# A change to a kernel

A Trainium2 kernel in Tile. Each change is traced through the code before it is run; then its result is given, and at the end why.

## The inputs

From the reference program:

~~~python
kernel_name = 'mk_gnn_resnorm_d1_gnn_128_8f17db'
def setup_inputs(seed: int = 0):
    np.random.seed(seed)
    _w = jnp.asarray
    def _rec_inputs():
        import jax
        import jax.numpy as jnp
        _gk = jax.random.key(seed)
        x = -0.0008691 + 1 * jax.random.normal(jax.random.fold_in(_gk, 1), (50000, 128), jnp.float32)
        _s = jax.random.randint(jax.random.fold_in(_gk, 2), (800000,), 0, 50000, jnp.int32)
        _d = jax.random.randint(jax.random.fold_in(_gk, 3), (800000,), 0, 50000, jnp.int32)
        _loop = jnp.arange(50000, dtype=jnp.int32)
        src = jnp.concatenate([_s, _d, _loop])
        dst = jnp.concatenate([_d, _s, _loop])
        _o = jnp.argsort(dst, stable=True)
        src = src[_o]
        dst = dst[_o]
        edge_type_2 = jax.random.randint(jax.random.fold_in(_gk, 12), (1650000,), 0, 2, jnp.int32)
        return x, src, dst, edge_type_2
    x, src, dst, edge_type_2 = _rec_inputs()
    def _L0_gnn_setup():
        import jax, jax.numpy as jnp
        import numpy as np
        IN_DIM = 128
        OUT_DIM = 128
        N_NODES = 10000
        N_EDGES = 640000
        key = jax.random.key(seed)
        ks = jax.random.split(key, 9)
        X = jax.random.normal(ks[0], (N_NODES, IN_DIM), dtype=jnp.float32)
        edge_index = jax.random.randint(ks[1], (2, N_EDGES), 0, N_NODES, dtype=jnp.int64)
        edge_types = jax.random.randint(ks[2], (N_EDGES,), 0, 2, dtype=jnp.int64)
        s = 1.0 / np.sqrt(IN_DIM)
        W_data = jax.random.uniform(ks[3], (OUT_DIM, IN_DIM), minval=-s, maxval=s, dtype=jnp.float32)
        b_data = jax.random.uniform(ks[4], (OUT_DIM,), minval=-s, maxval=s, dtype=jnp.float32)
        W_control = jax.random.uniform(ks[5], (OUT_DIM, IN_DIM), minval=-s, maxval=s, dtype=jnp.float32)
        b_control = jax.random.uniform(ks[6], (OUT_DIM,), minval=-s, maxval=s, dtype=jnp.float32)
        W_self = jax.random.uniform(ks[7], (OUT_DIM, IN_DIM), minval=-s, maxval=s, dtype=jnp.float32)
        b_self = jax.random.uniform(ks[8], (OUT_DIM,), minval=-s, maxval=s, dtype=jnp.float32)
        return {'X': X, 'edge_index': edge_index, 'edge_types': edge_types, 'W_data': W_data, 'b_data': b_data, 'W_control': W_control, 'b_control': b_control, 'W_self': W_self, 'b_self': b_self}
    _L0_gnn_all = _L0_gnn_setup()
    _L0_gnn_in = {k: v for k, v in _L0_gnn_all.items() if k in ('W_data', 'b_data', 'W_control', 'b_control', 'W_self', 'b_self', )}
    del _L0_gnn_all
    return {
        "x": x,
        "src": src,
        "dst": dst,
        "edge_type_2": edge_type_2,
        "L0_gnn_W_data": _L0_gnn_in["W_data"],
        "L0_gnn_b_data": _L0_gnn_in["b_data"],
        "L0_gnn_W_control": _L0_gnn_in["W_control"],
        "L0_gnn_b_control": _L0_gnn_in["b_control"],
        "L0_gnn_W_self": _L0_gnn_in["W_self"],
        "L0_gnn_b_self": _L0_gnn_in["b_self"],
    }
~~~

## The kernel

This version passes the check below. Parts that the changes do not touch are left out, as marked.

~~~python
import numpy as np
from contextlib import ExitStack
from itertools import zip_longest
import concourse.bacc as bacc
import concourse.bass as bass
import concourse.tile as tile
from concourse import mybir
from concourse._compat import with_exitstack
from concourse.bass_utils import run_bass_kernel_spmd
from concourse.masks import make_identity
F32 = mybir.dt.float32
BF16 = mybir.dt.bfloat16
# ... lines 13 to 23 left out
E = 1650000
P = 128
# ... lines 26 to 28 left out
R = 12
W = 60
Q = 2
PASS = 6
B = 112
C = R * Q
F = 46
LATE = 10
FX = LATE + F
TURNS = (12, 12)
S = sum(TURNS)
# ... lines 40 to 42 left out
R1 = R + 1
C1 = Q * R1
SIZES = [P] * R
SIZE = sum(SIZES)
CE = Q * SIZE
BE = CE + Q * (F + S)
NBLK = 2 + (E + LATE - CE) // BE
REST = E + LATE - CE - (NBLK - 2) * BE
REST_ROWS = [min(n, max(0, REST - q * SIZE - sum(SIZES[:r]))) for q in range(Q) for r, n in enumerate(SIZES)]
RCH = sum(n > 0 for n in REST_ROWS)
assert len(SIZES) == R and sum(REST_ROWS) == REST
GB = 10
GROUPS = -(-NBLK // GB)
GC = GB * C1
AHEAD = 2
SLOTS = 10
RAHEAD = 5
LOOP = 2048.0
# ... lines 61 to 63 left out
NCH = CPP * P
# ... lines 65 to 72 left out
TBL = GROUPS * GB
GS = GB * Q
PAD = 16
SPAN = 8
WIDE = SPAN * B
WG = -(-NBLK // SPAN)
CLAMPED = "it was clamped to this"
def plain(b):
    return b == 0 or b >= NBLK - 1
def row_bcast(ap, n=P):
    return bass.AP(tensor=ap.tensor, offset=ap.offset, ap=[[0, n], *ap.ap])
def straight(ctx, tc, c, x, x_t, edges_t, edges_f, src_x, dst_first, first_p, out):
    nc = tc.nc
# ... lines 86 to 97 stand in the diff
    idx0 = keep.tile([P, C1], I32, name="idx0")
    nc.sync.dma_start(idx0, edges_t[:, :C1])
# ... lines 100 to 110 stand in the diff
    nc.gpsimd.affine_select(out=below, in_=ones_b, pattern=[[1, P]], compare_op=ALU.is_gt, fill=0.0,
                            base=0, channel_multiplier=-1)
    nc.vector.tensor_copy(num_ps, num)
    rank_no = keep.tile([P, FX], F32, name="rank_no")
    nc.vector.tensor_scalar(rank_no, num[:, :FX], -LOOP - LATE, None, op0=ALU.add)
    nc.vector.tensor_copy(rank_no_ps, rank_no)
    node_no = keep.tile([Q * FX, 2 * P], F32, name="node_no")
    nc.gpsimd.iota(node_no, pattern=[[1, 2 * P]], base=1, channel_multiplier=0,
                   allow_small_or_imprecise_dtypes=True)
    to_row = keep.tile([P, 2, P], BF16, name="to_row")
    nc.vector.memset(to_row, 0.0)
    for t in range(2):
        nc.vector.memset(to_row[:, t, t:t + 1], 1.0)
    bias = keep.tile([3, D], F32, name="bias")
    for i, b in enumerate((c["b_data"], c["b_ctrl"], c["b_self"])):
        nc.scalar.dma_start(bias[i:i + 1, :], row_bcast(b, 1))
    ones_f = keep.tile([P, 1], F32, name="ones_f")
    nc.vector.memset(ones_f, 1.0)
    runs = keep.tile([P, 4, PAD + GS + 1], F32, name="runs")
    nc.vector.memset(runs, 0.0)
    fills_f = keep.tile([P, 1], F32, name="fills_f")
    nc.vector.memset(fills_f, float(F))
    last_f = keep.tile([P, 1], F32, name="last_f")
    nc.vector.memset(last_f, float(COLS - 1))
    row_of = keep.tile([GB, 2, GB], BF16, name="row_of")
# ... lines 136 to 141 stand in the diff
    most = keep.tile([P, GROUPS], F32, name="most")
    one_g = {}
    def load_edges(g):
        t = eds.tile([1, GB * X], I32, name="one_g")
        nc.sync.dma_start(t, src_x[None, g * GB * X:(g + 1) * GB * X])
        one_g[g] = t
        t = eds.tile([P, 3, GB, C1], I32, name="sdt", bufs=1)
        nc.sync.dma_start(t.rearrange("p m b c -> p (m b c)"), edges_t[:, g * 3 * GC:(g + 1) * 3 * GC])
        f = eds.tile([GB, 3, Q * FX], I32, name="sdt_f", bufs=1)
        nc.sync.dma_start(f.rearrange("b m f -> b (m f)"), edges_f[g * GB:(g + 1) * GB, :])
        loads[g] = {n: t[:, m] for m, n in enumerate("sdt")} | {n + "f": f[:, m] for m, n in enumerate("sdt")}
# ... lines 153 to 159 left out
    nc.vector.memset(base[:, NBLK - 1:, :], float(N - B))
    before = keep.tile([P, BL, 1], F32, name="before")
    nc.vector.tensor_scalar(before, base, -1.0, None, op0=ALU.add)
    begin = keep.tile([P, BL, Q], F32, name="begin")
    nc.vector.tensor_tensor(begin, first_i, base.to_broadcast([P, BL, Q]), op=ALU.subtract)
    nc.vector.tensor_scalar(begin, begin, 0.0, float(B - W), op0=ALU.max, op1=ALU.min)
    two_p = keep.tile([GB, 2, Q * GROUPS], I32, name="two_p")
    nc.sync.dma_start(two_p, first_p.rearrange("b (m g) -> b m g", m=2))
    base_p = keep.tile([GB, Q * GROUPS], F32, name="base_p")
    nc.vector.tensor_scalar(base_p, two_p[:, 1, :], 0.0, float(N - B), op0=ALU.max, op1=ALU.min)
    begin_p = keep.tile([GB, Q * GROUPS], F32, name="begin_p")
    nc.vector.tensor_tensor(begin_p, two_p[:, 0, :], base_p, op=ALU.subtract)
    nc.vector.tensor_scalar(begin_p, begin_p, 0.0, float(B - W), op0=ALU.max, op1=ALU.min)
    nc.vector.tensor_tensor(begin_p, begin_p, base_p, op=ALU.add)
    nc.vector.tensor_tensor(begin, begin, base.to_broadcast([P, BL, Q]), op=ALU.add)
# ... lines 175 to 180 left out
    shift = keep.tile([1, NBLK], F32, name="shift")
    def block_numbers():
        nc.vector.memset(bases_f, float(N - B))
        nc.vector.tensor_copy(bases_f[:, :NBLK], base[0:1, :NBLK, 0])
        nc.vector.tensor_scalar(wide, first_of_span[:, :, 0:1].to_broadcast([1, WG, SPAN]), float(N - WIDE), None, op0=ALU.min)
        nc.vector.tensor_tensor(within, first_of_span, wide, op=ALU.subtract)
        nc.vector.tensor_tensor(at_i[:, :NBLK, :Q], begin[0:1, :NBLK, :], base[0:1, :NBLK].to_broadcast([1, NBLK, Q]),
                                op=ALU.subtract)
        nc.vector.tensor_scalar(at_i[:, :, 3], within.rearrange("o w s -> o (w s)"), 0.0, float(WIDE - B), op0=ALU.max, op1=ALU.min)
        nc.vector.tensor_scalar(base_i[:, :, 0], wide[:, :, 0], 4.0, None, op0=ALU.mult)
        nc.vector.tensor_scalar(base_i[:, :, 1:1 + SPAN], first_of_span, float(ROW), None, op0=ALU.mult)
        nc.vector.memset(shift, 0.0)
        nc.vector.tensor_tensor(shift[:, 1:], base[0:1, 1:NBLK, 0], base[0:1, :NBLK - 1, 0], op=ALU.subtract)
        nc.vector.tensor_scalar(at_i[:, :NBLK, 2], shift, 0.0, float(B), op0=ALU.max, op1=ALU.min)
# ... lines 195 to 201 left out
    def columns_of(d, t, first, name):
        nz = eds.tile(list(d.shape), F32, name="nz" + name, bufs=1)
        one = ones_f[:d.shape[0], :, None] if len(d.shape) == 3 else ones_f[:d.shape[0], :]
        nc.vector.scalar_tensor_tensor(nz, t, 0.0, one.to_broadcast(list(d.shape)), op0=ALU.not_equal, op1=ALU.mult)
        rel = eds.tile(list(d.shape), F32, name="rel" + name, bufs=1)
        for r, a, f in first(rel, d):
            nc.vector.tensor_tensor(r, a, f, op=ALU.subtract)
        col = eds.tile(list(d.shape), F32, name="col" + name, bufs=1 if name else 2)
        nc.vector.scalar_tensor_tensor(col, nz, float(W), rel, op0=ALU.mult, op1=ALU.add)
        return col, rel, nz
    def check(d, rel, at, name):
        chk = eds.tile(list(d.shape), F32, name="chk" + name, bufs=1)
        nc.vector.scalar_tensor_tensor(chk, d, float(DST_PAD), rel, op0=ALU.is_lt, op1=ALU.mult)
        axes = AX.XY if len(d.shape) == 3 else AX.X
        nc.vector.tensor_reduce(at[0], chk, axes, ALU.min)
        nc.vector.tensor_reduce(at[1], chk, axes, ALU.max)
    def packed(src, col):
        lim = eds.tile(list(col.shape), F32, name="lim", bufs=1)
        nc.vector.scalar_tensor_tensor(lim, col, 0.0, last_f[:, :, None].to_broadcast(list(col.shape)),
                                       op0=ALU.max, op1=ALU.min)
# ... lines 222 to 227 stand in the diff
        steps = "p b (q r) -> p b q r"
        def first_of(rel, d):
            yield (rel.rearrange(steps, r=R1), d.rearrange(steps, r=R1),
                   first[:, :, :, None].to_broadcast([P, GB, Q, R1]))
        def first_of_f(rel, d):
# ... lines 233 to 248 stand in the diff
        check(a["df"], rel_f, [stats[:GB, 1, m, g:g + 1] for m in range(2)], "_f")
        v = packed(a["s"], col)
        v_f = eds.tile([GB, 3, Q * FX], BF16, name="v_f")
        hi = eds.tile([GB, Q * FX], I32, name="hi", bufs=1)
        nc.vector.tensor_single_scalar(hi, a["sf"], COLS.bit_length() - 1, op=ALU.logical_shift_right)
        with nc.allow_low_precision(reason="whole numbers below 256 times a power of two"):
            nc.vector.scalar_tensor_tensor(v_f[:, 0, :], col_f, 0.0, last_f[:GB].to_broadcast([GB, Q * FX]),
                                           op0=ALU.max, op1=ALU.min)
            nc.vector.scalar_tensor_tensor(v_f[:, 1, :], hi, -float(COLS), a["sf"], op0=ALU.mult, op1=ALU.add)
            nc.vector.scalar_tensor_tensor(v_f[:, 2, :], v_f[:, 1, :], -1.0, a["sf"], op0=ALU.mult, op1=ALU.add)
        cb = eds.tile([P, GB, C1], F32, name="cb")
# ... lines 260 to 267 stand in the diff
        nc.vector.scalar_tensor_tensor(up[:, 0, PAD + 1:], rank[:, :, R], -1.0, fills_f.to_broadcast([P, GS]),
                                       op0=ALU.mult, op1=ALU.add)
        if g == 0:
            nc.vector.memset(up[:, 0, PAD:PAD + 1 + at], 0.0)
        else:
            nc.vector.tensor_tensor(up[:, 0, PAD:PAD + 1], late_g[g - 1][:, GS:], late_g[g - 1][:, GS:], op=ALU.max)
        by, i = 1, 0
        while by <= GS:
            nc.vector.tensor_tensor(up[:, 1 - i, PAD:], up[:, i, PAD:], up[:, i, PAD - by:PAD + GS + 1 - by], op=ALU.add)
            by, i = 2 * by, 1 - i
        total = up[:, i, PAD:]
        least, by, i = up[:, i, :], 1, 0
        while by <= GS:
            nc.vector.tensor_tensor(low[:, i, PAD:], least[:, PAD:], least[:, PAD - by:PAD + GS + 1 - by], op=ALU.min)
            least, by, i = low[:, i, :], 2 * by, 1 - i
        late = eds.tile([P, GS + 1], F32, name="late")
# ... lines 284 to 286 left out
            nc.vector.tensor_reduce(most[:, g:g + 1], late[:, at + 1:n + 1], AX.X, ALU.max)
        else:
            nc.vector.memset(most[:, g:g + 1], 0.0)
        of_step = rk.rearrange("p b (q r) -> p (b q) r", r=R1)
        nc.vector.tensor_tensor(of_step, of_step, late[:, :GS, None].to_broadcast([P, GS, R1]), op=ALU.subtract)
        stay = eds.tile([P, GB, C1], F32, name="stay")
        nc.vector.scalar_tensor_tensor(stay, rk, F - LOOP, v, op0=ALU.is_ge, op1=ALU.mult)
        col_g[g], rk_g[g], stay_g[g], cb_g[g], vp_g[g] = col, rk, stay, cb, v_f
        if g == GROUPS - 1:
            idxs[NBLK - 1] = a["s"][:, NBLK - 1 - g * GB, :]
    def spread(b):
# ... lines 298 to 312 stand in the diff
                                rank_no_ps[:, None, :].to_broadcast([P, C1, FX]), op=ALU.is_equal)
        new = fil.tile([P, C1, FX], F32, name="new", bufs=1)
        nc.vector.tensor_tensor(new.rearrange("p (q r) f -> p q r f", r=R1), m.rearrange("p (q r) f -> p q r f", r=R1),
                                vf.rearrange("p (q f) -> p q f", f=FX)[:, :, None, :].to_broadcast([P, Q, R1, FX]),
                                op=ALU.mult)
        v = fil.tile([P, C1], F32, name="v_new")
        nc.vector.tensor_reduce(v, new, AX.X, ALU.add)
        vi = fil.tile([P, C1], I32, name="vi")
        nc.vector.tensor_tensor(vi, v, stay_g[g][:, i, :], op=ALU.add)
        idx = fil.tile([P, C1], I32, name="idx", bufs=RAHEAD + 2)
        nc.vector.tensor_single_scalar(idx, vi, COLS.bit_length() - 1, op=ALU.logical_shift_right)
        nc.vector.scalar_tensor_tensor(col_g[g][:, i, :], idx, -float(COLS), vi, op0=ALU.mult, op1=ALU.add)
        idxs[b] = idx
        old = fil.tile([P, C1, FX], F32, name="old", bufs=1)
        nc.vector.tensor_tensor(old, m, cb[:, :, None].to_broadcast([P, C1, FX]), op=ALU.mult)
        by = fil.tile([P, Q, FX], BF16, name="by")
        with nc.allow_low_precision(reason="whole numbers below 256, one of them not 0"):
            nc.vector.tensor_reduce(by, old.rearrange("p (q r) f -> p q f r", r=R1), AX.X, ALU.add)
        bys[b] = by
    def left_out_columns(b):
        if not plain(b):
            pc = sums_at[b % 2]
            nc.tensor.matmul(pc, bys.pop(b).rearrange("p q f -> p (q f)"), ones_b[:, 0:1], start=True, stop=True)
            pcs[b] = pc
    def left_out_matrix(b):
        if not plain(b):
            z = fil.tile([Q * FX, 2, P], BF16, name="z", bufs=RAHEAD + 1)
            at = fil.tile([Q * FX, 1], F32, name="at")
            nc.vector.tensor_copy(at, pcs.pop(b))
            nc.vector.tensor_scalar(z.rearrange("p t n -> p (t n)"), node_no, at, None, op0=ALU.is_equal)
            zs[b] = z
    def left_out_numbers(b):
        if not plain(b):
            z = zs.pop(b)
            pl = ps_l.tile([P, 3, P], F32, name="pl")
            nc.tensor.matmul(pl[:, :2, :].rearrange("p t n -> p (t n)"), ones_b[:Q * FX, :],
                             z.rearrange("p t n -> p (t n)"), start=True, stop=True)
            for t in range(2):
                nc.tensor.matmul(pl[:, 2, :], to_row[:Q * FX, t, :], z[:, t, :], start=t == 0, stop=t == 1)
            pls[b] = pl
    def left_out_rows(b):
        if not plain(b):
            rows = pls[b][:, :2, :B]
            nc.vector.tensor_tensor(rows, rows, xTs[b][:, None, :].to_broadcast([P, 2, B]), op=ALU.mult)
    def chunks_of(b, q):
        n = RCH if b == NBLK - 1 else C if b < NBLK else 0
        return range(q * R, max(q * R, min((q + 1) * R, n)))
    def column(k):
        return k // R * R1 + k % R
    def steps_of(b):
        return [q for q in range(Q) if len(chunks_of(b, q))]
    def passes_of(b):
        of = 2 if b == NBLK - 1 else PASS
        for p in range(C // of):
            q = p * of // R
            yield q, [k for k in chunks_of(b, q) if k // of == p]
# ... lines 369 to 371 left out
    x_t_bytes = x_t.bitcast(U8)
    out_bytes = out.rearrange("n d -> (n d)").bitcast(U8)
    wides, places = {}, {}
    def window(b):
        if b % SPAN:
            return
        n = min(SPAN, NBLK - b)
        w = b // SPAN
        _, regs = nc.values_load_multi_w_load_instructions(
            base_i[0:1, w, :1 + n], engines=[SP], min_val=0, max_val=(N - B) * ROW,
            skip_runtime_bounds_check_because=CLAMPED)
# ... lines 383 to 389 stand in the diff
        _, regs = nc.values_load_multi_w_load_instructions(
            at_i[0:1, b, :], engines=[DVE], min_val=0, max_val=WIDE - B, skip_runtime_bounds_check_because=CLAMPED)
        tops = [B - W] * Q + [B, WIDE - B]
        places[b] = [nc.s_assert_within(r, 0, top, skip_runtime_bounds_check_because=CLAMPED)
                     for r, top in zip(regs, tops)]
        xT = stp.tile([P, B], F32, name="xT", bufs=5)
        nc.vector.tensor_copy(xT, wides[b // SPAN][:, bass.ds(places[b][3], B)])
        xTs[b] = xT
    def onehot(b):
        g, i = divmod(b, GB)
        oh = ohp.tile([P, C1, 2 * W], F32, name="oh")
        nc.vector.tensor_tensor(oh, col_g[g][:, i, :, None].to_broadcast([P, C1, 2 * W]),
                                num_ps[:, None, :].to_broadcast([P, C1, 2 * W]), op=ALU.is_equal)
        ohs[b] = oh
    def counts(b):
        cnt = ohp.tile([P, Q, 2 * W], BF16, name="cnt")
        with nc.allow_low_precision(reason="whole numbers up to R1"):
            nc.vector.tensor_reduce(cnt, ohs[b].rearrange("p (q r) w -> p q w r", r=R1), AX.X, ALU.add)
        cnts[b] = cnt
    ROW_SLOTS = AHEAD + 2
# ... lines 410 to 412 left out
    def offsets(b):
        if not plain(b):
            g, i = divmod(b, GB)
            ats[b] = stp.tile([1, X], I32, name="at_x", bufs=AHEAD + 2)
            nc.vector.tensor_scalar(ats[b], one_g[g][:, i * X:(i + 1) * X], float(ROW), None, op0=ALU.mult)
    def part_of(n, part):
        return -(-n * part // (4 * LOADS)) * 4 if part < LOADS else n
    def single_rows(b, part):
        if part == 0:
            ys[b] = stp.tile([S, Q, D], F32, name="yx", bufs=ROW_SLOTS)
# ... lines 423 to 430 left out
        for pair in zip_longest(*both):
            for dma, sem, q, k, at, row in filter(None, pair):
                copy = dma.dma_start(ys[b][at + k:at + k + 1, q, :].bitcast(U8), x_bytes[:, bass.ds(row, ROW)])
                copy.then_inc(sem, 16)
                tc.no_tile_sem_insts.add(copy.ins.name)
# ... lines 436 to 445 left out
    def gathers(b, ks):
# ... lines 447 to 449 left out
        for k in ks:
            r = REST_ROWS[k] if b == NBLK - 1 else SIZES[k % R]
# ... lines 452 to 455 left out
            tc.no_tile_sem_insts.add(copy.ins.name)
            tc.add_to_no_dep_group(f"rows{b}_{ks[0]}", copy.ins)
        seen[i] += 16 * len(ks)
        wait = nc.tensor.wait_ge(landed[i], seen[i])
        tc.declare_fence(wait.ins, group=f"rows{b}_{ks[0]}")
        return y
    def products(b, q, ks):
        y = gathers(b, ks)
        of_step = chunks_of(b, q)
        if ks[0] == of_step[0]:
            accs[b, q] = ps.tile([P, 3, W], F32, name="acc")
        acc = accs[b, q]
        for k in ks:
            r = REST_ROWS[k] if b == NBLK - 1 else SIZES[k % R]
            nc.tensor.matmul(acc[:, :2, :].rearrange("p t w -> p (t w)"), y[:r, k % PASS, :], ohs[b][:r, column(k), :],
                             start=k == of_step[0], stop=plain(b) and k == of_step[-1])
        if ks[-1] == of_step[-1]:
            if not plain(b):
                if q == 0:
                    rows_fetched(b)
                nc.tensor.matmul(acc[:, :2, :].rearrange("p t w -> p (t w)"), ys[b][:, q, :],
                                 ohs[b][:S, q * R1 + R, :], start=False, stop=True)
            for t in range(2):
                nc.tensor.matmul(acc[:, 2, :], to_row[:, t, :], cnts[b][:, q, t * W:(t + 1) * W],
                                 start=t == 0, stop=t == 1)
    def add(b, q):
        part = sums[b % RING][:, :, bass.ds(places[b][q], W)]
        nc.vector.tensor_tensor(part, accs.pop((b, q)), part, op=ALU.add)
    def begin_sums(b):
        part = sums[b % RING][:, :, :B]
        if b == 0:
            return
        old = sums[(b - 1) % RING][:, :, bass.ds(places[b][2], B)]
        if plain(b):
            nc.vector.tensor_copy(part, old)
        else:
            nc.vector.tensor_tensor(part, pls.pop(b)[:, :, :B], old, op=ALU.add)
    def own_part(b):
        both = ps_o.tile([B, 2, D], F32, name="po")
        po, xT = both[:, 0, :], xTs.pop(b)
        nc.tensor.transpose(both[:, 1, :], xT, c["ident"])
        nc.tensor.matmul(po, xT, c["wselfT"], start=True, stop=False)
        pos[b] = both
    def layer(b):
        if b not in pos:
            own_part(b)
        a = sums[b % RING]
        po = pos[b][:, 0, :]
        nc.tensor.matmul(po, a[0:3, 2, :B], bias, start=False, stop=False)
        for t in range(2):
            nc.tensor.matmul(po, a[:, t, :B], c["wmsgT"][:, t * D:(t + 1) * D], start=False, stop=t == 1)
    def moments(b):
        h = stp.tile([B, D], F32, name="h", bufs=4)
        po = pos.pop(b)
        nc.vector.tensor_copy(h, po[:, 1, :])
        nc.vector.scalar_tensor_tensor(h, po[:, 0, :], 0.0, h, op0=ALU.max, op1=ALU.add)
        st = stp.tile([B, 6], F32, name="st")
        nc.vector.bn_stats(st, h)
        bs = together(b)
        if b == bs[0]:
            mvs[b] = stp.tile([B, 2, 2], F32, name="mv")
        mv = mvs[bs[0]][:, b - bs[0], :]
        nc.vector.bn_aggr(mv, st)
        hs[b] = h
    def together(b):
        return range(b, b + 1) if b == NBLK - 1 else range(b // 2 * 2, min(b // 2 * 2 + 2, NBLK - 1))
    def pair(b):
        return together(b) if b == together(b)[-1] else ()
    def root(bs):
        sd = stp.tile([B, 2], F32, name="sd")
        nc.scalar.activation(sd[:, :len(bs)], mvs[bs[0]][:, :len(bs), 1], AF.Sqrt, bias=c["eps"][:B, :])
        sds[bs[0]] = sd
    def store(bs):
        mv = mvs.pop(bs[0])
        rstd = stp.tile([B, 2], F32, name="rstd")
        nc.vector.reciprocal(rstd[:, :len(bs)], sds.pop(bs[0])[:, :len(bs)])
        for i, b in enumerate(bs):
            o = stp.tile([B, D], F32, name="o", bufs=4)
            nc.vector.tensor_scalar(o, hs.pop(b), mv[:, i, 0:1], rstd[:, i:i + 1], op0=ALU.subtract, op1=ALU.mult)
            os_[b] = o
    def store_rows(b):
        rows = out_bytes[bass.ds(bases.pop(b), B * ROW)].rearrange("(p e) -> p e", e=ROW)
        nc.sync.dma_start(rows, os_.pop(b).bitcast(U8))
    def find_bad():
# ... lines 540 to 549 left out
        nc.vector.tensor_scalar(bad[:, 1:2], mm[:, 1:2], float(W), None, op0=ALU.is_ge)
        gap = keep.tile([1, 5], F32, name="gap")
        nc.vector.tensor_reduce(gap[:, 3:4], within.rearrange("o w s -> o (w s)")[:, :NBLK], AX.X, ALU.min)
        nc.vector.tensor_reduce(gap[:, 4:5], within.rearrange("o w s -> o (w s)")[:, :NBLK], AX.X, ALU.max)
        nc.vector.tensor_scalar(gap[:, 3:4], gap[:, 3:4], 0.0, None, op0=ALU.is_lt)
        nc.vector.tensor_scalar(gap[:, 4:5], gap[:, 4:5], float(WIDE - B), None, op0=ALU.is_gt)
        nc.vector.tensor_reduce(gap[:, 0:1], shift, AX.X, ALU.min)
        nc.vector.tensor_reduce(gap[:, 1:2], shift, AX.X, ALU.max)
        nc.vector.tensor_scalar(gap[:, 0:1], gap[:, 0:1], 0.0, None, op0=ALU.is_lt)
        nc.vector.tensor_scalar(gap[:, 1:2], gap[:, 1:2], float(B), None, op0=ALU.is_gt)
        pb = ps_o.tile([B, 2, D], F32, name="po")[:, 0, :]
        nc.tensor.matmul(pb[:3, 0:1], bad, ones, start=True, stop=True)
        both = keep.tile([3, 1], F32, name="both")
        nc.vector.tensor_copy(both, pb[:3, 0:1])
        pc = ps_o.tile([B, 2, D], F32, name="po")[:, 0, :]
        nc.tensor.matmul(pc[:1, 0:1], both, ones[:3, 0:1], start=True, stop=True)
        nc.vector.tensor_copy(gap[:, 2:3], pc[:1, 0:1])
# ... lines 567 to 572 stand in the diff
    block_numbers()
    for b in range(1, AHEAD + 1):
        offsets(b)
# ... lines 576 to 584 stand in the diff
    for b in range(1, AHEAD):
        onehot(b)
# ... lines 587 to 603 stand in the diff
        if i == 0 and g + 1 < GROUPS:
# ... lines 605 to 669 stand in the diff
    store(pair(b))
    store_rows(b)
def general(ctx, tc, c, x, src, dst, etype, out):
    nc = tc.nc
    ident, eps, wmsgT, wselfT = c["ident"], c["eps"], c["wmsgT"], c["wselfT"]
    const = ctx.enter_context(tc.tile_pool(name="gen", bufs=1))
    dram = ctx.enter_context(tc.tile_pool(name="dram", bufs=1, space=bass.MemoryType.DRAM))
    table = dram.tile([N, 2 * D], F32, name="table")
    cext = dram.tile([2, NCH], F32, name="cext")
    bounds = dram.tile([2, QB * P], I32, name="bounds")
    node = const.tile([P, NB], F32, name="node")
# ... lines 681 to 693 left out
    with tc.tile_pool(name="tab", bufs=2) as tab, \
            tc.tile_pool(name="rng", bufs=2) as rng, \
            tc.tile_pool(name="rng1", bufs=1) as rng1, \
            tc.tile_pool(name="tab_ps", bufs=2, space=bass.MemoryType.PSUM) as tab_ps:
# ... lines 698 to 711 left out
        nc.vector.tensor_scalar(hi, lo, float(NB), None, op0=ALU.add)
        PIECES = 8
        W = NCH // PIECES
        part_f = rng1.tile([P, QB, PIECES], F32, name="part_f")
        part_l = rng1.tile([P, QB, PIECES], F32, name="part_l")
        for i in range(PIECES):
            ext = rng.tile([P, 2, W], F32, name="ext")
            for m in range(2):
                nc.scalar.dma_start(ext[:, m, :], row_bcast(cext[m, i * W:(i + 1) * W]))
            num_f = rng.tile([P, W], F32, name="num_f")
            nc.gpsimd.iota(num_f, pattern=[[1, W]], base=i * W - int(BIG), channel_multiplier=0,
                           allow_small_or_imprecise_dtypes=True)
            num_l = rng.tile([P, W], F32, name="num_l")
            nc.gpsimd.iota(num_l, pattern=[[1, W]], base=i * W + 1, channel_multiplier=0,
                           allow_small_or_imprecise_dtypes=True)
            for q in range(QB):
                s_f = rng.tile([P, W], F32, name="s_f")
                nc.vector.scalar_tensor_tensor(s_f, ext[:, 1, :], lo[:, q:q + 1], num_f,
                                               op0=ALU.is_ge, op1=ALU.mult)
                nc.vector.tensor_reduce(part_f[:, q, i:i + 1], s_f, AX.X, ALU.min)
                s_l = rng.tile([P, W], F32, name="s_l")
                nc.vector.scalar_tensor_tensor(s_l, ext[:, 0, :], hi[:, q:q + 1], num_l,
                                               op0=ALU.is_lt, op1=ALU.mult)
# ... lines 735 to 739 left out
        nc.vector.tensor_scalar(fl_i[:, 0, :], fl[:, 0, :], BIG, None, op0=ALU.add)
# ... lines 741 to 751 left out
        def messages(x_sb, y_sb, np_, js):
            for j0 in range(0, js, 2):
# ... lines 754 to 759 left out
                py = tab_ps.tile([P, 2, 2 * D], F32, name="py")
                for j in range(n):
                    nc.tensor.matmul(py[:np_, j, :], xT[:, j, :np_], wmsgT, start=True, stop=True)
                    nc.vector.tensor_tensor(y_sb[:np_, j0 + j, :], py[:np_, j, :],
                                            bmsg[:np_].rearrange("p t d -> p (t d)"), op=ALU.add)
# ... lines 765 to 776 left out
    grp = ctx.enter_context(tc.tile_pool(name="grp", bufs=2))
    idxp = ctx.enter_context(tc.tile_pool(name="idxp", bufs=G))
    ohp = ctx.enter_context(tc.tile_pool(name="ohp", bufs=2))
    gat = ctx.enter_context(tc.tile_pool(name="gat", bufs=2 * U))
    ps = ctx.enter_context(tc.tile_pool(name="ps", bufs=2, space=bass.MemoryType.PSUM))
    ps_t = ctx.enter_context(tc.tile_pool(name="ps_t", bufs=2, space=bass.MemoryType.PSUM))
    CHUNK_OK = "the search for it gives no other number"
    def unit(first, lo_col, acc_ps, started):
# ... lines 785 to 792 left out
        nc.vector.scalar_tensor_tensor(idx, s, 2.0, ctl, op0=ALU.mult, op1=ALU.add)
        rel = idxp.tile([P, U], F32, name="rel")
        nc.vector.tensor_scalar(rel, d, lo_col, None, op0=ALU.subtract)
        oh = ohp.tile([P, U, NB], F32, name="oh")
        nc.vector.tensor_tensor(oh, rel[:, :, None].to_broadcast([P, U, NB]),
                                node[:, None, :].to_broadcast([P, U, NB]), op=ALU.is_equal)
# ... lines 799 to 804 left out
    with tc.For_i(0, BGROUPS, 1) as g:
# ... lines 806 to 810 left out
        for j in range(G):
# ... lines 812 to 820 left out
            nc.vector.tensor_tensor(acc[:, j, :], pa, bself[:NB, :], op=ALU.add)
        most = nc.values_load(most_t[0:1, bass.ds(g, 1)], min_val=-NCH, max_val=NCH,
                              skip_runtime_bounds_check_because=CHUNK_OK)
        with tc.If(most > U):
            with tc.For_i(0, G, 1) as j:
# ... lines 826 to 832 left out
                with tc.For_i(f + U, e, U) as c:
# ... lines 834 to 836 left out
                    nc.vector.tensor_tensor(acc[:, bass.ds(j, 1), :], acc[:, bass.ds(j, 1), :],
                                            pr[:, None, :], op=ALU.add)
        h = grp.tile([NB, G, D], F32, name="h")
        nc.vector.scalar_tensor_tensor(h, acc, 0.0, x_g, op0=ALU.max, op1=ALU.add)
# ... lines 841 to 850 left out
        for j in range(G):
            nc.vector.tensor_scalar(o[:, j, :], h[:, j, :], mv[:, j, 0:1], rstd[:, j:j + 1],
                                    op0=ALU.subtract, op1=ALU.mult)
        nc.sync.dma_start(out[bass.ds(g * (G * NB), G * NB), :].rearrange("(j p) d -> p j d", p=NB), o)
@with_exitstack
def gnn_resnorm(
    ctx: ExitStack,
# ... lines 858 to 875 left out
):
    nc = tc.nc
    const = ctx.enter_context(tc.tile_pool(name="const", bufs=1))
# ... lines 879 to 885 left out
    with tc.tile_pool(name="wts_ps", bufs=3, space=bass.MemoryType.PSUM) as wts_ps:
# ... lines 887 to 904 left out
def kernel(**inputs):
    arrays = {k: np.ascontiguousarray(inputs[k], dtype=np.float32) for k in _FLOATS}
    lists, fillers = [], []
    for k, pad in (("src", 0), ("dst", DST_PAD), ("edge_type_2", 0)):
        a = np.asarray(inputs[k], dtype=np.int32)
        arrays[k] = np.pad(a, (0, EPAD - E), constant_values=pad)
        end = CE + (NBLK - 2) * BE - LATE
# ... lines 912 to 914 left out
        steps = rest.reshape(TBL - 1, Q, SIZE + S + F)
        cols = np.full((TBL, Q, R1, P), pad, np.int32)
        for r, n in enumerate(SIZES):
            at = sum(SIZES[:r])
            cols[0, :, r, :n] = a[:CE].reshape(Q, SIZE)[:, at:at + n]
            cols[1:, :, r, :n] = steps[:, :, at:at + n]
            cols[NBLK - 1, :, r, :n] = rest[NBLK - 2, :CE].reshape(Q, SIZE)[:, at:at + n]
        cols[1:NBLK - 1, :, R, :S] = steps[:NBLK - 2, :, SIZE:SIZE + S]
        fills = np.full((TBL * Q, FX), pad, np.int32)
        own = steps[:NBLK - 2, :, SIZE + S:].reshape((NBLK - 2) * Q, F)
        fills[Q:(NBLK - 1) * Q, LATE:] = own
        fills[Q + 1:(NBLK - 1) * Q, :LATE] = own[:-1, F - LATE:]
        ones = np.full((TBL, X), pad, np.int32)
        single = steps[:, :, SIZE:SIZE + S]
# ... lines 929 to 931 left out
        firsts.reshape(-1)[Q + 1:(NBLK - 1) * Q] = fills[Q + 1:(NBLK - 1) * Q, 0]
        lists.append(cols.reshape(TBL * C1, P).T.reshape(P, GROUPS, GC))
        fillers.append(fills.reshape(TBL, Q * FX))
        if k == "src":
            arrays["src_x"] = ones.reshape(-1)
        if k == "dst":
            arrays["dst_first"] = firsts.reshape(-1)
            both = np.stack([firsts, np.repeat(firsts[:, :1], Q, 1)]).reshape(2, GROUPS, GB, Q)
            arrays["first_p"] = np.ascontiguousarray(both.transpose(2, 0, 3, 1).reshape(GB, 2 * Q * GROUPS))
    arrays["edges_t"] = np.ascontiguousarray(np.stack(lists, axis=2).reshape(P, GROUPS * 3 * GC))
# ... lines 942 to 954 left out
~~~

## The check

Each version is built for the chip and then run in the instruction-level simulator with its race detector on. The run must end, and the outputs must be finite and agree with the reference within bounds. A version can fail by a data race, a semaphore race, a deadlock, NaN or inf, wrong values, a read of memory that it has not written, or a refusal by the build. The simulator fills memory that was never written with NaN and refuses most reads of bytes that still belong to an earlier tile. Tile gives a tile its slot at its first write; tiles of one tag take their slots in the order in which the code first writes them, while other ready work may be reordered; a deadlock over slots is found when the kernel is built.

## Change 1, to the kernel above

~~~diff
--- before.py
+++ after.py
@@ -86,12 +86,11 @@
     keep = ctx.enter_context(tc.tile_pool(name="keep", bufs=1))
     keep_ps = ctx.enter_context(tc.tile_pool(name="keep_ps", bufs=1, space=bass.MemoryType.PSUM))
     eds = ctx.enter_context(tc.tile_pool(name="eds", bufs=2))
-    ohp = ctx.enter_context(tc.tile_pool(name="ohp", bufs=AHEAD + 1))
+    ohp = ctx.enter_context(tc.tile_pool(name="ohp", bufs=AHEAD + 2))
     gat = ctx.enter_context(tc.tile_pool(name="gat", bufs=SLOTS))
     fil = ctx.enter_context(tc.tile_pool(name="fil", bufs=2))
     stp = ctx.enter_context(tc.tile_pool(name="stp", bufs=3))
     ps = ctx.enter_context(tc.tile_pool(name="ps", bufs=4, space=bass.MemoryType.PSUM))
-    ps_r = ctx.enter_context(tc.tile_pool(name="ps_r", bufs=1, space=bass.MemoryType.PSUM))
     ps_l = ctx.enter_context(tc.tile_pool(name="ps_l", bufs=1, space=bass.MemoryType.PSUM))
     ps_o = ctx.enter_context(tc.tile_pool(name="ps_o", bufs=1, space=bass.MemoryType.PSUM))
     ctx.enter_context(tc.manual_schedule())
@@ -100,11 +99,12 @@
     num = keep.tile([P, 2 * W], F32, name="num")
     nc.gpsimd.iota(num, pattern=[[1, 2 * W]], base=0, channel_multiplier=0,
                    allow_small_or_imprecise_dtypes=True)
-    FILL = Q * FX + C1
-    small = keep_ps.tile([P, 2 * W + FX + 2 * FILL + 2], F32, name="small")
-    num_ps, rank_no_ps = small[:, :2 * W], small[:, 2 * W:2 * W + FX]
-    lists = [small[:, 2 * W + FX + i * FILL:][:, :FILL] for i in range(2)]
-    sums_at = [small[:Q * FX, 2 * W + FX + 2 * FILL + i:][:, :1] for i in range(2)]
+    fixed = keep_ps.tile([P, 2 * W + FX + 2 * C1], F32, name="fixed")
+    num_ps, rank_no_ps = fixed[:, :2 * W], fixed[:, 2 * W:2 * W + FX]
+    olds = [fixed[:, 2 * W + FX + i * C1:][:, :C1] for i in range(2)]
+    made_ps = keep_ps.tile([P, Q * FX + GS * (R + 1) + 2], F32, name="made")
+    vf_ps, rank = made_ps[:, :Q * FX], made_ps[:, Q * FX:Q * FX + GS * (R + 1)].rearrange("p (s r) -> p s r", r=R + 1)
+    sums_at = [made_ps[:Q * FX, Q * FX + GS * (R + 1) + i:][:, :1] for i in range(2)]
     ones_b = keep.tile([P, P], BF16, name="ones_b")
     nc.vector.memset(ones_b, 1.0)
     below = keep.tile([P, P], BF16, name="below")
@@ -136,6 +136,7 @@
     nc.vector.tensor_copy(row_of[:, 0, :], c["ident"][:GB, :GB])
     nc.vector.tensor_scalar(row_of[:, 1, :], c["ident"][:GB, :GB], float(COLS), None, op0=ALU.mult)
     loads = {}
+    hs_g = {}
     col_g, rk_g, stay_g, cb_g, vp_g, late_g = {}, {}, {}, {}, {}, {}
     stats = keep.tile([P, 2, 2, GROUPS], F32, name="stats")
     nc.vector.memset(stats, 0.0)
@@ -222,6 +223,20 @@
         v = eds.tile(list(col.shape), F32, name="v")
         nc.vector.scalar_tensor_tensor(v, src, float(COLS), lim, op0=ALU.mult, op1=ALU.add)
         return v
+    def loops(g):
+        a = loads[g]
+        steps = "p b (q r) -> p b q r"
+        h = eds.tile([P, GB, Q, R1], BF16, name="h_loop", bufs=1)
+        nc.vector.memset(h, 0.0)
+        nc.vector.tensor_tensor(h[:, :, :, :R], a["s"].rearrange(steps, r=R1)[:, :, :, :R],
+                                a["d"].rearrange(steps, r=R1)[:, :, :, :R], op=ALU.is_equal)
+        hs_g[g] = h.rearrange("p b q r -> p (b q) r")
+    def ranks(g):
+        hs_ = hs_g[g]
+        nc.tensor.matmul(rank, below, hs_, start=True, stop=False)
+        for r in range(R):
+            nc.tensor.matmul(rank[:, :, r + 1:], ones_b, hs_[:, :, r:r + 1].to_broadcast([P, GB * Q, R - r]),
+                             start=False, stop=r == R - 1)
     def columns(g):
         a = loads.pop(g)
         first = begin[:, g * GB:(g + 1) * GB, :]
@@ -233,16 +248,7 @@
             each = "b (q f) -> b q f"
             yield (rel.rearrange(each, f=FX), d.rearrange(each, f=FX),
                    begin_p.rearrange("b (q g) -> b q g", q=Q)[:, :, g:g + 1].to_broadcast([GB, Q, FX]))
-        h = eds.tile([P, GB, Q, R1], BF16, name="h_loop", bufs=1)
-        nc.vector.memset(h, 0.0)
-        nc.vector.tensor_tensor(h[:, :, :, :R], a["s"].rearrange(steps, r=R1)[:, :, :, :R],
-                                a["d"].rearrange(steps, r=R1)[:, :, :, :R], op=ALU.is_equal)
-        rank = ps_r.tile([P, GB * Q, R1], F32, name="rank")
-        hs_ = h.rearrange("p b q r -> p (b q) r")
-        nc.tensor.matmul(rank, below, hs_, start=True, stop=False)
-        for r in range(R):
-            nc.tensor.matmul(rank[:, :, r + 1:], ones_b, hs_[:, :, r:r + 1].to_broadcast([P, GB * Q, R - r]),
-                             start=False, stop=r == R - 1)
+        hs_ = hs_g.pop(g)
         col, rel, nz = columns_of(a["d"], a["t"], first_of, "")
         check(a["d"], rel, [stats[:, 0, m, g:g + 1] for m in range(2)], "")
         col_f, rel_f, _ = columns_of(a["df"], a["tf"], first_of_f, "_f")
@@ -260,8 +266,8 @@
         nc.vector.scalar_tensor_tensor(cb, nz, float(P), a["d"], op0=ALU.mult, op1=ALU.add)
         nc.vector.tensor_tensor(cb, cb, before[:, g * GB:(g + 1) * GB, :].to_broadcast([P, GB, C1]), op=ALU.subtract)
         rk = eds.tile([P, GB, C1], F32, name="rk")
-        nc.vector.scalar_tensor_tensor(rk.rearrange("p b c -> p (b c)"), h.rearrange("p b q r -> p (b q r)"), -LOOP,
-                                       rank.rearrange("p s r -> p (s r)"), op0=ALU.mult, op1=ALU.add)
+        nc.vector.scalar_tensor_tensor(rk.rearrange("p b (q r) -> p (b q) r", r=R1), hs_, -LOOP, rank,
+                                       op0=ALU.mult, op1=ALU.add)
         at = Q if g == 0 else 0
         n = (min((g + 1) * GB, NBLK - 1) - g * GB) * Q
         up, low = runs[:, :2], runs[:, 2:]
@@ -298,15 +304,13 @@
         if plain(b):
             return
         g, i = divmod(b, GB)
-        vf = lists[b % 2][:, :Q * FX]
         for m in range(3):
-            nc.tensor.matmul(vf, row_of[:, min(m, 1), i:i + 1].to_broadcast([GB, P]), vp_g[g][:, m, :], start=m == 0, stop=m == 2)
+            nc.tensor.matmul(vf_ps, row_of[:, min(m, 1), i:i + 1].to_broadcast([GB, P]), vp_g[g][:, m, :], start=m == 0, stop=m == 2)
     def fill(b):
         if plain(b):
             return
         g, i = divmod(b, GB)
-        two = lists[b % 2]
-        vf, cb = two[:, :Q * FX], two[:, Q * FX:]
+        vf, cb = vf_ps, olds[b % 2]
         nc.vector.tensor_copy(cb, cb_g[g][:, i, :])
         m = fil.tile([P, C1, FX], F32, name="m", bufs=1)
         nc.vector.tensor_tensor(m, rk_g[g][:, i, :, None].to_broadcast([P, C1, FX]),
@@ -383,7 +387,7 @@
         for i in range(n):
             bases[b + i] = regs[1 + i]
         at = nc.s_assert_within(regs[0], 0, (N - WIDE) * 4, skip_runtime_bounds_check_because=CLAMPED)
-        xw = stp.tile([P, WIDE], F32, name="xw")
+        xw = stp.tile([P, WIDE], F32, name="xw", bufs=2)
         nc.sync.dma_start(xw.bitcast(U8), x_t_bytes[:, bass.ds(at, 4 * WIDE)])
         wides[w] = xw
     def positions(b):
@@ -567,6 +571,8 @@
         total = keep.tile([1, 1], F32, name="total")
         nc.vector.tensor_reduce(total, gap, AX.X, ALU.add)
         nc.vector.tensor_copy(c["bad"], total)
+    loops(0)
+    ranks(0)
     columns(0)
     spread(1)
     fill(1)
@@ -576,9 +582,6 @@
     window(0)
     onehot(0)
     counts(0)
-    left_out_columns(1)
-    left_out_matrix(1)
-    positions(0)
     clear_sums()
     spread(2)
     fill(2)
@@ -587,17 +590,11 @@
         counts(b)
         for part in range(LOADS):
             single_rows(b, part)
-    made, fresh = 2, [2]
-    ready = []
-    for b in range(NBLK):
+    made, fresh = 2, [1, 2]
+    late_pcs, ready = [], []
+    for b in range(NBLK - 1):
         if b == NBLK - 2:
             find_bad()
-        if b == NBLK - 1:
-            if pair(b - 2):
-                store(pair(b - 2))
-                ready.extend(pair(b - 2))
-            while ready:
-                store_rows(ready.pop(0))
         if b + 3 < NBLK:
             window(b + 3)
         g, i = divmod(b, GB)
@@ -605,65 +602,82 @@
             load_edges(g + 1)
         due, fresh = fresh, range(made + 1, min(b + RAHEAD, made + (2 if b > GB // 2 else 1), NBLK - 1) + 1)
         made += len(fresh)
-        for f in fresh:
-            spread(f)
-        if b > 0:
-            add(b - 1, steps_of(b - 1)[-1])
-        begin_sums(b)
-        if b == NBLK - 1:
-            layer(b - 1)
-            moments(b - 1)
-            root(pair(b - 1))
-            own_part(b)
-            store(pair(b - 1))
-            for done in pair(b - 1):
-                store_rows(done)
-            for step, ks in passes_of(b):
-                if ks:
-                    products(b, step, ks)
-                    if step not in steps_of(b)[-1:] and ks[-1] == chunks_of(b, step)[-1]:
-                        add(b, step)
-            break
         offsets(b + AHEAD + 1)
         if b + AHEAD < NBLK:
             onehot(b + AHEAD)
             counts(b + AHEAD)
-        last = steps_of(b)[-1:]
+        if i == GB // 2 - 2 and g + 1 < GROUPS:
+            loops(g + 1)
+        for f in fresh:
+            spread(f)
+            fill(f)
         for q, (step, ks) in enumerate(passes_of(b)):
             if ks:
                 products(b, step, ks)
-            if q == 0:
+            if q == 1 and b > 0:
+                if b > 1:
+                    layer(b - 2)
+                left_out_numbers(b - 1)
+            if q == 2:
+                for f in late_pcs:
+                    left_out_matrix(f)
                 for f in due:
                     left_out_columns(f)
-                for f in fresh:
-                    fill(f)
-            if q == 1 and b > 0:
-                layer(b - 1)
-            if q == 1:
-                left_out_numbers(b + 1)
-            if ks and step not in last and ks[-1] == chunks_of(b, step)[-1]:
-                add(b, step)
-            if q == 1 and b > 0:
-                moments(b - 1)
-            if q == 1:
-                for f in due:
-                    left_out_matrix(f)
-            if q == 1 and b + 1 < NBLK:
-                positions(b + 1)
-                left_out_rows(b + 1)
-            if q == 2 and i == GB // 2 - 1 and g + 1 < GROUPS:
-                columns(g + 1)
-            if q == 1 and b > 1 and pair(b - 2):
-                store(pair(b - 2))
-                ready.extend(pair(b - 2))
+                late_pcs = due
+                if i == GB // 2 - 2 and g + 1 < GROUPS:
+                    ranks(g + 1)
+            if q == 2 and b > 0:
+                positions(b - 1)
+                left_out_rows(b - 1)
+                begin_sums(b - 1)
+                for step in steps_of(b - 1):
+                    add(b - 1, step)
+                if b > 1:
+                    moments(b - 2)
+                if b > 2 and pair(b - 3):
+                    store(pair(b - 3))
+                    ready.extend(pair(b - 3))
+                if b > 1 and pair(b - 2):
+                    root(pair(b - 2))
+                if i == GB // 2 - 1 and g + 1 < GROUPS:
+                    columns(g + 1)
             if q < LOADS and not plain(b + AHEAD):
                 single_rows(b + AHEAD, q)
-            if q == 3 and b > 0 and pair(b - 1):
-                root(pair(b - 1))
             if q == 3 and ready:
                 store_rows(ready.pop(0))
     b = NBLK - 1
-    add(b, steps_of(b)[-1])
+    layer(b - 2)
+    left_out_numbers(b - 1)
+    positions(b - 1)
+    left_out_rows(b - 1)
+    begin_sums(b - 1)
+    for step in steps_of(b - 1):
+        add(b - 1, step)
+    moments(b - 2)
+    if pair(b - 3):
+        store(pair(b - 3))
+        ready.extend(pair(b - 3))
+    if pair(b - 2):
+        root(pair(b - 2))
+    layer(b - 1)
+    if pair(b - 2):
+        store(pair(b - 2))
+        ready.extend(pair(b - 2))
+    while ready:
+        store_rows(ready.pop(0))
+    positions(b)
+    begin_sums(b)
+    moments(b - 1)
+    root(pair(b - 1))
+    own_part(b)
+    store(pair(b - 1))
+    for done in pair(b - 1):
+        store_rows(done)
+    for step, ks in passes_of(b):
+        if ks:
+            products(b, step, ks)
+            if ks[-1] == chunks_of(b, step)[-1]:
+                add(b, step)
     layer(b)
     moments(b)
     root(pair(b))
~~~

### Trace

1. Hunks in order.
 - Pools: `ohp` goes from 3 to 4 bufs; `ps_r` is dropped.
 - `small` is split into `fixed` (num, rank numbers, two `olds`) and `made` (`vf_ps`, `rank`, `sums_at`).
 - `hs_g` is added; `loops(g)` and `ranks(g)` are cut out of `columns(g)`.
 - `rk` is computed through 3-D views.
 - `spread`/`fill` share one `vf_ps` in place of two.
 - `xw` goes from 3 to 2 bufs.
 - Preamble: `left_out_columns(1)`, `left_out_matrix(1)` and `positions(0)` are removed; `fresh` starts as `[1, 2]`.
 - Main loop: `fill` moves to the top of an iteration, the adds of a block's first step, moments, layer and stores shift one block later, and positions two. The tail is unrolled.

2. Constants. SIZE = 1536, CE = 3072, BE = 3212, NBLK = 2 + 1646938 // 3212 = 514, REST = 2394, RCH = 12 + 7 = 19. GS = 20, R1 = 13, FX = 56.

3. PSUM space. `fixed` is 120 + 56 + 52 = 228 words and `made` is 112 + 260 + 2 = 374 words, one bank each. With `ps` 4, `ps_l` 1 and `ps_o` 1, the total is 8 banks. It fits.

4. Do the three groups in the `made` bank break each other's accumulation? The Trainium skill's PSUM page says `first_mm` clears the bits of a whole bank, not the data, so only open groups are harmed. `spread` emits its three matmuls together, `ranks` emits its 13 together, and `left_out_columns` is one matmul. No group is open while another starts, and finished `rank` data survives until `columns` in the next iteration.

5. New operands. `rk` reads `hs_` in SBUF and `rank` in PSUM: one PSUM input. `old` reads `m` and `olds[b % 2]`; `new` reads `m` and `vf_ps`. Each has one PSUM input. The slice `rank[:, :, r + 1:]` has 12 - r columns, matching the broadcast `R - r`. Legal.

6. Loops and ranks. `loops(g+1)` runs at i = 3, `ranks(g+1)` at i = 3 q = 2, and `columns(g+1)` at i = 4 q = 2. `load_edges(g+1)` comes at i = 0, and `h_loop` (1 buf) is popped before its next writer. Group g+1 is first wanted by `spread` at the top of i = 5. Present in time.

7. Accumulators. In iteration b, q = 0 and q = 2 allocate two `acc` tiles while both of block b-1 still live: 4 of 4. The adds of b-1 follow in q = 2, so the next q = 0 finds a free slot.

8. Left-out chain. Iteration 0 has due = [1, 2], with columns at q = 2. Iteration 1 runs `left_out_matrix(1)` and `(2)`, then columns(3). Iteration 2 q = 1 runs `left_out_numbers(1)`, whose `zs[1]` exists. In the steady state z is made at f-3 and read at f+1, about 4 to 5 live against 6 bufs. `sums_at` is copied by matrix before columns rewrite it; a pair due together has opposite parity.

9. `ps_l` and `ps_o`, one buf each. `left_out_numbers(b-1)` is followed by `begin_sums(b-1)`; `layer(b-2)` is followed by `moments(b-2)`. In the tail, layer(511), moments(511), layer(512), moments(512), `own_part(513)` keeps one live. `find_bad` sits between iterations, when no `po` lives.

10. SBUF. `oh` is 26·120·4 = 12480 B and `cnt` 480 B, so one more buf adds 12960 B; `xw` gives back 3584 B. Net growth is 9376 B. Some pool tiles are left out, so the total cannot be formed; nothing printed shows it over.

11. `xw` with 2 bufs. Window 2 is loaded at iteration 13; the last `positions` on window 0 is block 7, at iteration 8. Enough.

12. What does moving `fill` do to the tag `by`? The line is `by = fil.tile([P, Q, FX], BF16, name="by")`, and `fil` has `bufs=2`. The only reader printed is `bys.pop(b)` in `left_out_columns`. Previously `left_out_columns(1)` stood before `fill(2)`, and each iteration ran `left_out_columns` of `due` before `fill` of `fresh`. At most two `by` tiles lived.
 Now the preamble does `fill(1)` and `fill(2)`: both slots taken, no reader emitted. Iteration 0 has made = 2, fresh = range(3, 4), and calls `spread(3)`, `fill(3)` before the passes. The `tensor_reduce` into by(3) needs a third slot. The reader that frees by(1) is `left_out_columns(1)`, at q = 2 of the same iteration, later in code order.

13. Does it recur? Steady state with one fresh block has by(b+4) and by(b+5): two, fine. At b = 6, made goes from 8 to min(11, 10) = 10 with due = [8]: `fill(9)`, `fill(10)` gives three. At b = 7, due = [9, 10] and fresh = [11, 12] want four.

14. Could other work proceed and free the slot? On hardware queues alone, PE after `spread(3)` needs only `ohs[0]`, the counts, gathers and free accumulators until it reaches `left_out_columns(1)`; none waits on DVE work after `fill(3)`. So per-engine queues would not form a cycle. But the kernel enters `tc.manual_schedule()`, which points to instructions placed in code order rather than picked from ready work. Under that, by(3) asks for a slot before the instruction that releases one has been placed, and the build sees a slot deadlock. This point is the uncertain one.

15. Other tags in code order: `idx` 7 bufs against 6 live; `oh` 4 against 3; `h` 4 against 3 (moments(2) before store of [0, 1]); `o` 4; `xT` 5, with layer one iteration behind. `at` is used immediately. None exceeds its bufs.

16. Tail values. Pass steps at b = 513 are chunks 0..11 and 12..18, each ending in `add(b, step)`; `begin_sums(513)` precedes them and `positions(513)` precedes that. Nothing is added twice.

17. Weighing. Values, bits and banks close. The single mismatch is `by`: three tiles wanted from two slots at `fill(3)`, with the freeing reader later in the code. If slots are handed out in code order it is certain and met first, at the build. If engines are scheduled separately the version would pass. The forecast is a slot deadlock.

Verdict before the run: it deadlocks (chance of passing: 30 in 100).

### Result

The version deadlocked.

~~~text
DeadlockException: Deadlock detected!
Tile y_3715 (needed by I-3718, InstDMACopy from kernel.py::456) is waiting for a slot of tag 'y' (without tag= or offset=, a tile's tag is its name) of pool 'gat' (bufs=10); all of that tag's slots are held by y_2806, y_2880, y_3054, y_3095, y_3151, y_3206, y_3380, y_3421, y_3486, y_3541.
Tile by_2529 (needed by I-2530, InstTensorReduce from kernel.py::334) is waiting for a slot of tag 'by' (without tag= or offset=, a tile's tag is its name) of pool 'fil' (bufs=2); all of that tag's slots are held by by_2185, by_2510.
If the tiles on a line above must be live at the same time, raise bufs= for their tag or give some of them another tag.
  line 962, in kernel: with tile.TileContext(nc) as tc:
~~~

## Trying a fix

Step 13 found it. By spacing, by_2185 is fill(8) at b = 5, and by_2510 and by_2529 are fill(9) and fill(10) at b = 6. At b = 7, by needs four slots.

~~~diff
--- before.py
+++ after.py
@@ -330,5 +330,5 @@
         old = fil.tile([P, C1, FX], F32, name="old", bufs=1)
         nc.vector.tensor_tensor(old, m, cb[:, :, None].to_broadcast([P, C1, FX]), op=ALU.mult)
-        by = fil.tile([P, Q, FX], BF16, name="by")
+        by = fil.tile([P, Q, FX], BF16, name="by", bufs=4)
         with nc.allow_low_precision(reason="whole numbers below 256, one of them not 0"):
             nc.vector.tensor_reduce(by, old.rearrange("p (q r) f -> p q f r", r=R1), AX.X, ALU.add)
~~~

The most by tiles alive are those of blocks 9 to 12 at b = 7, so four slots let every fill run before the next left_out_columns. The z, idx, oh and acc counts stay within their bufs. The cost is 448 bytes per partition on top of the growth in oh. The risks left are the SBUF total and the row copies' hand-placed semaphores in left-out lines, now used under another order; both look smaller than the fault cured. Chance of passing: 77 in 100.

The patched version passed the check.

The run confirms that four `by` slots clear the deadlock and that the row order and SBUF total hold in the check; the patched version was not run on a chip. It does not prove the path through `left_out_matrix(7)`, which rests on the id spacing and the bank rule. The patch cures the fault, keeps the whole change and gives up 448 bytes per partition. The printed code shows no other tag that is short.

## Why change 1 failed

The rule that decides is Tile's own: it orders the accesses of two engines to one PSUM bank of one tensor. The parity of `sums_at` therefore gives no freedom, and a matmul into `made` waits for the Vector copy before it in code. Before the change, `left_out_columns` of `due` stood before both `fill` of `fresh` and `left_out_matrix`, so the freeing reader never depended on the blocked reduce.

On a chip. The build stops while the instructions are being ordered, so no program exists and nothing reaches a chip.

The trace in hindsight. The forecast was right, by a partly wrong route. Step 12 found the tag, and step 13 counted b = 6 and 7 correctly. Step 14 is false in "and the build sees a slot deadlock", said of by(3): at b = 0 `late_pcs` is empty, so `left_out_columns(1)` can run and free by(1). Its "So per-engine queues would not form a cycle" was reasoned for b = 0 alone and is false at b = 6. Step 17 is false in placing the fault "at `fill(3)`", where the shortage clears, and in "If engines are scheduled separately the version would pass". Step 8 checked only the parity of `sums_at`, not the shared bank. Step 14 rested on a guess about `manual_schedule`; the ids in the message fit a b = 0 shortage that cleared.

To carry over. When a producer is moved ahead of the reader that frees its tag, count live tiles on every trip, above all on those that make two. Where the slots are short, follow that reader's waits, including the order imposed by other data in the same PSUM bank. It is a deadlock only if they lead back to the blocked producer.
